# A change to a kernel

A Trainium2 kernel in raw Bass. Each change is traced through the code before it is run; then its result is given, and at the end why.

## The inputs

The reference program's inputs, by name, type and shape:

~~~text
x: float32 [8, 128, 128]
ctx_1024: float32 [8, 120, 128]
L0_attn_Wqkv: float32 [384, 128]
L0_attn_Wg: float32 [16, 128]
L0_attn_bg: float32 [16]
L0_attn_Wb: float32 [16, 128]
L0_attn_bb: float32 [16]
L0_attn_Wout: float32 [128, 128]
L0_xattn_Wq: float32 [128, 128]
L0_xattn_bq: float32 [128]
L0_xattn_Wk: float32 [128, 128]
L0_xattn_bk: float32 [128]
L0_xattn_Wv: float32 [128, 128]
L0_xattn_bv: float32 [128]
L0_xattn_Wo: float32 [128, 128]
L0_xattn_bo: float32 [128]
L0_ffn_W1: float32 [128, 512]
L0_ffn_b1: float32 [512]
L0_ffn_quantum_phases: float32 [512]
L0_ffn_quantum_weights_real: float32 [512]
L0_ffn_quantum_weights_imag: float32 [512]
L0_ffn_W2: float32 [512, 128]
L0_ffn_b2: float32 [128]
L1_attn_W_in: float32 [128, 512]
L1_attn_b_in: float32 [512]
L1_attn_W_x: float32 [256, 32]
L1_attn_b_x: float32 [32]
L1_attn_W_dt: float32 [256, 256]
L1_attn_b_dt: float32 [256]
L1_attn_W_out: float32 [256, 128]
L1_attn_b_out: float32 [128]
L1_attn_A_log: float32 [256, 16]
L1_attn_D_param: float32 [256]
L1_xattn_gamma_media: float32 [128]
L1_xattn_beta_media: float32 [128]
L1_xattn_gamma_lat: float32 [128]
L1_xattn_beta_lat: float32 [128]
L1_xattn_Wq: float32 [128, 1024]
L1_xattn_bq: float32 [1024]
L1_xattn_Wkv: float32 [128, 2048]
L1_xattn_bkv: float32 [2048]
L1_xattn_Wo: float32 [1024, 128]
L1_xattn_bo: float32 [128]
L1_ffn_W_r: float32 [128, 128]
L1_ffn_W_k: float32 [128, 128]
L1_ffn_W_v: float32 [128, 128]
L1_ffn_mu_r: float32 [128]
L1_ffn_mu_k: float32 [128]
~~~

## The kernel

This version passes the check below. Parts that the changes do not touch are left out, as marked.

~~~python
from contextlib import ExitStack
import numpy as np
import concourse.bass as bass
from concourse import mybir
F32 = mybir.dt.float32
BF16 = mybir.dt.bfloat16
ALU = mybir.AluOpType
ACT = mybir.ActivationFunctionType
AX = mybir.AxisListType
P = 128
B, T, D = 8, 128, 128
BT = B * T
HB = B // 2
BANK = 512
H, DH = 16, 8
# ... lines 16 to 18 left out
TC = 120
NM = TC // 16
NK = NM * 16
FF = 512
NF = FF // P
DI = 256
NH = DI // P
NS = 16
XH = 8
# ... lines 28 to 32 left out
PACKS = {
    "first": [("w_qkvgb", 3 * D + 2 * H), ("gate_bias", 2), ("xT", BT), ("ident", P)],
# ... lines 35 to 37 left out
    "late": [("w1", FF), ("b1", NF), ("theta", NF), ("w_re", NF), ("w_im", NF), ("w2", NF * D), ("w_in", 2 * DI),
             ("b_in", 2 * NH), ("w_x", NH * 2 * NS), ("w_dt", NH * DI), ("b_dt", NH), ("w_out", NH * D),
             ("a_log", NH * NS), ("d_skip", NH), ("b_x", 1), ("g_lat", 1), ("be_lat", 1), ("g_med", 1), ("be_med", 1),
             ("w_r", D), ("w_k", D), ("w_v", D), ("mu_r", 1), ("mu_k", 1),
             ("pick", 2 * NS)],
}
ROWS = ["bo0", "b2", "b_out", "bo1", "g_lat", "be_lat"]
RIDES = {
    "ctx_root": ("square", B - 1),
    "k_ps": ("square", B),
    "ctx_back": ("v_turned", 1),
    "y_back": ("gates_turned", 1),
    "kend_ps": ("norm_root", 2),
    "u_first": ("gates", 2),
    "w_ps": ("qkv_even", B // 2),
    "mean_rstd": ("gate_factor", 1),
    "inverse5": ("ctx_var", 1),
# ... lines 55 to 60 stand in the diff
    for name, n in PACKS[pack]:
        out[name] = (at, n)
        at += n
    return out, at
def decoder(nc, first, x, early, context, fold, late, rows, out):
    with ExitStack() as ctx:
        sems = {}
        def S(name):
            name = RIDES[name][0] if name in RIDES else name
            if name not in sems:
                sems[name] = ctx.enter_context(nc.semaphore(name))
            return sems[name]
        def after(name, n):
            return S(name), RIDES[name][1] + n
# ... lines 75 to 77 left out
        for pack in PACKS:
            cols, n = columns(pack)
            tiles[pack] = sb(f"{pack}_in", [P, n])
            for name, (at, w) in cols.items():
                where[name] = (pack, at, w)
        def W(name):
            pack, at, w = where[name]
            return tiles[pack][:, at:at + w]
        row_in = sb("rows_in", [P, len(ROWS), D])
        pick = sb("pick_wide", [3 * 2 * NS, NS, P], BF16)
        ident = W("ident")
# ... lines 89 to 91 left out
        key0 = sb("key0", [P, B, NK])
        val0 = sb("val0", [P, B, D])
        kvT = sb("kvT", [P, B, KV])
        kv_ctx = sb("kv_ctx", [P, B, D])
        kv_lat = sb("kv_lat", [P, B, D])
        fold_qk = sb("fold_qk", [P, XH, D])
        fold_vo = sb("fold_vo", [P, XH, D])
# ... lines 99 to 113 left out
        neg_a = sb("neg_a", [P, NH, NS])
        arena = sb("arena", [P, 27000])
        ps = ctx.enter_context(nc.psum_tensor("ps", [P, 8 * BANK], F32))
# ... lines 117 to 124 left out
        def halves(n, g):
            return ORDER.index((n, g)) + 1
# ... lines 127 to 133 left out
        def bank(k, n=1):
            return ps[:, k * BANK:(k + n) * BANK]
# ... lines 136 to 139 left out
        A = Arena()
# ... lines 141 to 143 left out
        A.at = 0
        sub_t = A(NC * 2 * DH * C)
        solved = A.at
        A.at = 0
        u_terms = A(2 * C * DH * (DH + 1)).rearrange("p (n i t j) -> p n i t j", n=2, t=C, i=DH)
        s_terms = A(2 * DH * DH * (C + 1)).rearrange("p (n i j t) -> p n i j t", n=2, i=DH, j=DH)
        A.at = max(A.at, solved)
# ... lines 151 to 154 left out
        A.at = end
# ... lines 156 to 171 left out
        NR = NC // 2
        gram = A.at
# ... lines 174 to 188 left out
        A = Arena()
# ... lines 190 to 196 left out
        A = Arena()
        u4 = A(NH * BT).rearrange("p (n t) -> p n t", n=NH)
        gz = A(NH * BT).rearrange("p (n t) -> p n t", n=NH)
        dt = A(NH * BT).rearrange("p (n t) -> p n t", n=NH)
        dtu = A(NH * BT).rearrange("p (n t) -> p n t", n=NH)
        bc_parts = A(BT // 2).bitcast(BF16)
        diag_d = A(NH * P).rearrange("p (n c) -> p n c", n=NH)
        late_q = A.at
        bc_f = A(BT)
        bc_r = A(BT)
        HW = BT // 2
        NFADE, NBUF = 6, 4
        fade = A(NFADE * HW).rearrange("p (n t) -> p n t", n=NFADE)
        hist_at = A.at
        hist = A(NBUF * HW).rearrange("p (n t) -> p n t", n=NBUF)
        seen = A(NBUF * HW).rearrange("p (n t) -> p n t", n=NBUF)
        c_wide = A(NBUF * HW).rearrange("p (n t) -> p n t", n=NBUF)
        dt_e = A(NH * BT).rearrange("p (n t) -> p n t", n=NH)
        dt_l = A(3 * HW).rearrange("p (n t) -> p n t", n=3)
        yg = dt_e
        s3_ang = arena[:, hist_at:hist_at + NF * BT].rearrange("p (n t) -> p n t", n=NF)
        s3_t = c_wide.rearrange("p n t -> p (n t)").rearrange("p (n t) -> p n t", n=2)
        s3_act = [tile.rearrange("p n t -> p (n t)").rearrange("p (f t) -> p f t", f=NF) for tile in (dt_e, gz)]
        NK4 = NH * NS
        NQ = 2 * NK4
        EARLY = 4
        c_rows = nc.dram_tensor("c_rows_dram", (NS, BT), F32).ap()
        def cols(g):
            return slice(g * HW, (g + 1) * HW)
        def at_step(q):
# ... lines 227 to 232 stand in the diff
            return bank((0, 5, 0, 6)[m])
        def c_ready(q):
            return S(f"c_wide{q % NBUF}"), 16 * (q // NBUF + 1)
        NU = 4 * B
        CTX_BANKS = (4, 6)
        QUERY_STEPS = [NK4 + k for k in (12, 13, 14, 16, 17, 22, 24, 26)]
        folded = [tiles["fold"][:, k * HW:(k + 1) * HW] for k in range(4)]
        lower = [arena[:, late_q + k * HW:late_q + (k + 1) * HW] for k in range(4)]
        s5_q = [folded + lower,
                [arena[:, 2 * NH * BT + k * HW:2 * NH * BT + (k + 1) * HW] for k in range(XH)]]
        s5_p = A(2 * 2 * KV).rearrange("p (n h k) -> p n h k", n=2, h=2)
        s5_pT = A(2 * 512).rearrange("p (n i) -> p n i", n=2)
        s5_z = W("xT").rearrange("p (n i) -> p n i", n=4)
# ... lines 246 to 282 left out
        def _(sp):
# ... lines 284 to 286 left out
            sp.dma_start(kv_ctx[0:TC], context).then_inc(S("ctx_in"), 16)
# ... lines 288 to 292 left out
            for g in range(2):
                sp.wait_ge(S("xdbl"), g + 1)
                sp.dma_start(c_rows[:, cols(g)], bc_f[NS:2 * NS, cols(g)]).then_inc(S(f"c_stored{g}"), 16)
                for q in range(g * NK4, (g + 1) * NK4):
# ... lines 297 to 299 left out
                    sp.dma_start(c_wide[:, q % NBUF], c_rows[q % NS, cols(g)].partition_broadcast(P)).then_inc(S(f"c_wide{q % NBUF}"), 16)
# ... lines 301 to 305 left out
        def _(ve):
# ... lines 307 to 364 left out
            for n, dst in ((0, K), (1, Q)):
                h = slice(n * T, (n + 1) * T)
                if n:
                    ve.wait_ge(*after("ctx_root", 1))
# ... lines 369 to 383 left out
            ve.wait_ge(*after("k_ps", 1))
            Kc = K.rearrange("p (c t) j -> p c t j", t=C)
            Kp = k_ps.rearrange("p (c t) j -> p c t j", t=C)
            at, rows_k = 0, []
# ... lines 388 to 400 left out
            ve.wait_ge(*after("w_ps", 1))
# ... lines 402 to 409 left out
            ve.wait_ge(*after("kend_ps", 1))
# ... lines 411 to 418 left out
            for c in range(NC):
                ut, st = u_terms[:, c % 2], s_terms[:, c % 2]
                if c == 0:
                    ve.wait_ge(*after("u_first", 1))
                if c == NC - NP:
                    ve.wait_ge(*after("w_ps", 2))
# ... lines 425 to 456 left out
            def key_rows(n):
                ve.wait_ge(S("key0_mm"), n + 1)
                stt(key0[:, n * HB:(n + 1) * HB],
                    bank(n)[:, 0:HB * TC].rearrange("p (b t) -> p b t", b=HB)[:, :, 0:NK], W("bk0"),
                    W("mask_k").unsqueeze(1).to_broadcast([P, HB, NK]), ALU.add, ALU.mult).then_inc(S("key0"), 1)
            def value_rows(n):
                ve.wait_ge(S("val0_mm"), n + 1)
                tt(val0[0:NK, n * HB:(n + 1) * HB], bank(6 + n)[0:NK].rearrange("p (b c) -> p b c", b=HB),
                   W("mask_v")[0:NK].unsqueeze(1).to_broadcast([NK, HB, D]), ALU.mult).then_inc(S("val0"), 1)
# ... lines 466 to 469 left out
            ve.wait_ge(S("o_rows_mm"), DH)
# ... lines 471 to 525 left out
            def last_fraction(m):
                ve.wait_ge(S("angle"), 7 + m)
                ve.wait_ge(S("fraction"), 2 + m)
                at = slice(m * 512, (m + 1) * 512)
                whole, turns = s3_t[:, 1, at], s3_ang[:, 3, at]
# ... lines 531 to 546 left out
            def b_left(g):
                ve.wait_ge(S("xdbl"), g + 1)
                ve.wait_ge(S("bc_high"), g + 1)
                return tt(bc_r[32:64, cols(g)], bc_f[0:32, cols(g)], bc_parts[0:32, cols(g)], ALU.subtract)
            def b_low(g):
                tt(bc_parts[64:96, cols(g)], bc_r[32:64, cols(g)], bc_parts[32:64, cols(g)],
                   ALU.subtract).then_inc(S("bc_parts"), 1)
            h0 = cols(0)
            ve.wait_ge(S("dt_exp"), 1)
            then(ts(dtu[:, 0, h0], bank(4), 1.0, None, ALU.add))
            stt(dtu[:, 0, h0], dtu[:, 0, h0], 1.0, bank(4), ALU.subtract, ALU.subtract).then_inc(S("dt_lost"), 1)
            b_left(0).then_inc(S("bc_left"), 1)
            ve.wait_ge(S("bc_left"), 1)
            then(nc.vector.tensor_copy(bc_parts[32:64, h0], bc_r[32:64, h0]))
            b_low(0)
            ve.wait_ge(S("dt_lost"), 1)
            ve.wait_ge(S("dt_relu"), 1)
            then(tt(dt[:, 0, h0], bank(0), dtu[:, 0, h0], ALU.subtract))
            ve.wait_ge(S("dt_log"), 1)
            tt(dt[:, 0, h0], bank(5), dt[:, 0, h0], ALU.add).then_inc(S("dt"), 1)
# ... lines 567 to 572 stand in the diff
                    ve.wait_ge(S("dtu_ready"), q // NS)
# ... lines 574 to 580 stand in the diff
                                             ALU.mult, ALU.add).then_inc(S("scan"), 1)
            def gate_turned(m):
                ve.wait_ge(*after("y_back", m + 1))
                ve.wait_ge(S("gz"), m + 1)
                at = cols(m // 2)
                tt(yg[:, m % 2, at], y_back(m), gz[:, m % 2, at], ALU.mult).then_inc(S("y_gated"), 1)
            def variances(g):
                h = slice(g * HB, (g + 1) * HB)
                statistics(range(g * HB, (g + 1) * HB), sbuf_rows(0))
# ... lines 590 to 608 left out
            for q in range(NQ):
# ... lines 610 to 618 left out
                if q == 21:
                    ve.wait_ge(*after("bc_mid", 1))
# ... lines 621 to 716 left out
        def _(po):
# ... lines 718 to 756 left out
            at = 0
# ... lines 758 to 781 left out
            for c in range(NC):
# ... lines 783 to 788 left out
                if c < NC - 1:
                    if c:
                        po.wait_ge(S("u_ready"), 2 * c)
                    else:
                        po.wait_ge(*after("u_first", 1))
# ... lines 794 to 842 left out
            for n in range(NH):
                ts(diag_d[:, n], ident, W("d_skip")[:, n:n + 1], None, ALU.mult).then_inc(S("diag_d"), 1)
# ... lines 845 to 851 left out
            def softplus(m, part):
# ... lines 853 to 869 left out
                if part == 5:
                    po.wait_ge(S("dt"), m + 1)
                    tt(kept_of(m), dt_of(m), u4[:, m % 2, cols(m // 2)], ALU.mult).then_inc(S("dtu_ready"), 1)
# ... lines 873 to 889 left out
            for q in range(NQ - 1):
# ... lines 891 to 900 left out
                if q == NK4 + 9:
                    po.wait_ge(S("fold_bo_sum"), 1)
                    tt(fold_bo[:], fold_bo[:], row_in[:, ROWS.index("bo1")], ALU.add).then_inc(S("fold_bo"), 1)
# ... lines 904 to 936 left out
        def _(ac):
            act = nc.scalar.activation
            tables = [0]
            def table_of(function):
                if tables[0]:
                    ac.wait_ge(S("table"), tables[0])
                act(table[:], ident[:, 0:1], function, bias=float(function == ACT.Ln)).then_inc(S("table"), 1)
                tables[0] += 1
            def columns_out(n, g):
                ac.wait_ge(S("turned"), (n - 1) * B + HB * (g + 1))
                act(xcol[:, g * HB:(g + 1) * HB], turned_bank(n, g).rearrange("p (b t) -> p b t", b=HB),
                    ACT.Copy).then_inc(S("xcol"), 1)
            def squared(b):
                act(sq[:, :, b], qkvt[:, 0:2 * DH, b], ACT.Square).then_inc(S("square"), 1)
            for b in range(0, B, 2):
                ac.wait_ge(S("qkv_mm"), b + 1)
                act(qkvt[:, :, b], bank(b)[:, 0:3 * D + 2 * H].rearrange("p (n h) -> p n h", h=H), ACT.Copy).then_inc(S("qkv_even"), 1)
# ... lines 954 to 973 left out
            act(k_ps, K, ACT.Copy).then_inc(S("k_ps"), 1)
            ac.wait_ge(S("w_start"), 1)
            ac.wait_ge(S("beta_v"), 1)
            act(w_ps[:, own], X[:, own, :, DH:], ACT.Copy).then_inc(S("w_ps"), 1)
            ac.wait_ge(S("late_in"), 16)
            act(pick[:], W("pick")[0:96, 0:NS].unsqueeze(2).to_broadcast([96, NS, P]), ACT.Copy).then_inc(S("pick"), 1)
            for g in range(2):
                ac.wait_ge(S("fold_qk_mm"), 4 * (g + 1))
                act(fold_qk[:, 4 * g:4 * g + 4], bank(6 + g).rearrange("p (h c) -> p h c", h=4), ACT.Copy).then_inc(S("fold_qk"), 1)
            ac.wait_ge(S("ctx_rstd"), 1)
            for b in range(B):
                act(kv_ctx[0:TC, b], kv_ctx[0:TC, b], ACT.Identity, bias=cmean_rstd[0:TC, b:b + 1],
                    scale=crstd[0:TC, b:b + 1]).then_inc(S("ctx_norm"), 1)
            ac.wait_ge(S("low_ready"), 1)
            ac.wait_ge(S("k_end"), 1)
            act(kend_ps, Kend.rearrange("p c t j -> p c j t"), ACT.Copy).then_inc(S("kend_ps"), 1)
            def raw_scores(t):
                k, n = (6, NC * t * (t + 1) // 2) if t < C - 1 else (7, 0)
                ac.wait_ge(S("att_mm"), 1 if t < C - 1 else 2)
                act(att[:, :, t, 0:t + 1], bank(k)[:, n:n + NC * (t + 1)].rearrange("p (c i) -> p c i", i=t + 1),
                    ACT.Copy).then_inc(S("att_raw"), 1)
            ac.wait_ge(S("cleared"), 4)
            ac.wait_ge(S("solved"), 1)
            act(U[:, 0], v_ps[:, 0].rearrange("p t i -> p i t"), ACT.Copy).then_inc(S("u_first"), 1)
            act(X[:, 1:NC - NP, :, 0:DH], v_ps[:, 1:NC - NP], ACT.Copy).then_inc(S("u_first"), 1)
            def outputs_out(g):
                n = (NR - g * NTAIL) * C
                ac.wait_ge(S("o_mm"), NR * (g + 1) - g * NTAIL)
                act(osb.rearrange("p (i t) -> p i t", i=DH)[:, :, g * NR * C:g * NR * C + n],
                    bank(6 + g)[:, 0:n * DH].rearrange("p (t i) -> p i t", i=DH), ACT.Copy).then_inc(S("osb"), 1)
            for c in range(NC - 1):
                if c == NC - 2:
                    outputs_out(0)
                if c == 1:
                    ac.wait_ge(*after("u_first", 2))
                if c == NC - NP - 1:
                    ac.wait_ge(S("solved_last"), 1)
                    act(w_lent, X[:, lent, :, DH:], ACT.Copy).then_inc(S("w_ps"), 1)
                if c:
                    if c >= 3:
                        ac.wait_ge(S("u_ready"), 2 * (c - 2))
                    act(u_terms[:, c % 2, :, :, DH], X[:, c, :, 0:DH].rearrange("p t i -> p i t"), ACT.Copy).then_inc(S("u0_laid"), 1)
# ... lines 1016 to 1018 left out
                act(s_terms[:, c % 2, :, :, C], state[:, c], ACT.Copy, scale=gcum[:, c, C - 1:C]).then_inc(S("s_laid"), 1)
# ... lines 1020 to 1022 left out
            act(u_terms[:, (NC - 1) % 2, :, :, DH], X[:, NC - 1, :, 0:DH].rearrange("p t i -> p i t"), ACT.Copy).then_inc(S("u0_laid"), 1)
# ... lines 1024 to 1026 left out
            act(ot[:, 512:].rearrange("p (n i) -> p n i", i=DH),
                bank(6, 2).rearrange("p (i n) -> p n i", i=DH)[:, P // 2:], ACT.Copy).then_inc(S("o_rows_second"), 1)
            ac.wait_ge(S("o_cols_mm"), 2 * HB)
            act(otT[:, 512:], bank(5), ACT.Copy).then_inc(S("o_cols_second"), 1)
# ... lines 1031 to 1033 left out
            def exponentials0(g):
                e = s2_e[:, g * HB * NK:(g + 1) * HB * NK]
                ac.wait_ge(S("score0_shift"), g + 1)
                act(e, e, ACT.Exp, scale=float(DH) ** -0.5).then_inc(S("exp0"), 1)
            def turned0(g):
                ac.wait_ge(S("probT0_mm"), HB * (g + 1))
                act(s2_pT[0:NK, g * 512:(g + 1) * 512], bank(4 + g)[0:NK], ACT.Copy).then_inc(S("probT0"), 1)
            def mixed0(g):
                ac.wait_ge(S("o0_mm"), HB * (g + 1))
                act(s2_oT[:, g * 512:(g + 1) * 512], bank(g), ACT.Identity, bias=W("bv0")).then_inc(S("o0"), 1)
# ... lines 1044 to 1053 left out
            act(na, na, ACT.Copy, scale=-1.0).then_inc(S("neg_a"), 1)
# ... lines 1055 to 1060 left out
            def angle(k, blocks=(0, 1)):
                for m in blocks:
                    f = 2 * (k % 2) + m
                    ac.wait_ge(S("hid_mm"), 2 * k + m + 1)
                    act(s3_ang[:, k, m * 512:(m + 1) * 512], bank(s3_banks[k] + m), ACT.Identity,
                        bias=s3_bias[:, f:f + 1], scale=0.1 / TWO_PI).then_inc(S("angle"), 1)
# ... lines 1067 to 1072 left out
            def sine(k):
                ac.wait_ge(S("fraction"), k + 1)
                act(s3_ang[:, k], s3_ang[:, k], ACT.Sin, scale=-2 * PI_F).then_inc(S("sine"), 1)
# ... lines 1076 to 1091 left out
            for m in range(2):
                ac.wait_ge(S("turned"), 2 * B + 2 * (m + 1))
                act(xcol[:, 2 * m:2 * m + 2], bank(4 - 3 * m)[:, 0:2 * T].rearrange("p (b t) -> p b t", b=2),
                    ACT.Copy).then_inc(S("xcol"), 1)
            def inner(n, g, k):
                ac.wait_ge(S("u_mm"), NH * g + n + 1)
                act(u4[:, n, cols(g)], bank(k), ACT.Silu, bias=W("b_in")[:, n:n + 1]).then_inc(S("u_in"), 1)
            def gate_in(n, g, k):
                ac.wait_ge(S("z_mm"), NH * g + n + 1)
                act(gz[:, n, cols(g)], bank(k), ACT.Silu, bias=W("b_in")[:, NH + n:NH + n + 1]).then_inc(S("gz"), 1)
            def rows_b(g, k):
                ac.wait_ge(S("xdbl_mm"), g + 1)
                act(bc_f[0:32, cols(g)], bank(k)[0:32], ACT.Identity, bias=W("b_x")[0:32]).then_inc(S("xdbl"), 1)
                act(bc_parts[0:32, cols(g)], bank(k)[0:32], ACT.Identity, bias=W("b_x")[0:32]).then_inc(S("bc_high"), 1)
# ... lines 1106 to 1111 left out
            def step_exp(m, dst):
                ac.wait_ge(S("dt_abs"), m + 1)
                act(dst, dst, ACT.Exp, scale=-1.0).then_inc(S("dt_exp"), 1)
# ... lines 1115 to 1117 left out
            def block_of(tile, m):
                return tile[:, m % 2, cols(m // 2)]
            def fading(q):
                g, n, s = at_step(q)
                if s == 0:
                    ac.wait_ge(S("dt"), q // NS + 1)
                if q >= NFADE:
                    ac.wait_ge(S("scan"), q - NFADE + 1)
                act(fade[:, q % NFADE].rearrange("p (b t) -> p b t", t=T)[:, :, 1:],
                    dt[:, n, cols(g)].rearrange("p (b t) -> p b t", t=T)[:, :, 1:], ACT.Exp,
                    scale=neg_a[:, n, s:s + 1]).then_inc(S("fade"), 1)
            for n in range(NH):
# ... lines 1130 to 1144 left out
            def latents_out(g):
                ac.wait_ge(S("turned"), 3 * B + HB * (g + 1))
                act(kvT[:, g * HB:(g + 1) * HB, TC:], bank(6 + g).rearrange("p (b t) -> p b t", b=HB), ACT.Identity,
                    bias=W("be_lat"), scale=W("g_lat")).then_inc(S("kvT_lat"), 1)
            def query_out(g, h):
                ac.wait_ge(S("q5_mm"), g * XH + h + 1)
                act(s5_q[g][h], query_bank(g, h), ACT.Identity,
                    bias=fold_bq[:, h:h + 1], scale=float(D) ** -0.5).then_inc(S("q5"), 1)
# ... lines 1153 to 1159 left out
            def turned_out(u):
# ... lines 1161 to 1163 left out
                act(s5_pT[:, u % 2], turned5_bank(u), ACT.Copy).then_inc(S("probT5"), 1)
            def mixed_out(u):
                ac.wait_ge(S("z5_mm"), u + 1)
                if u >= 4:
                    ac.wait_ge(S("y5_part"), u - 3)
                act(s5_z[:, u % 4], mixed5_bank(u), ACT.Copy).then_inc(S("z5"), 1)
            def y_out(m):
                ac.wait_ge(S("seen_used"), (m + 1) * NS)
                act(yg[:, m % 2, cols(m // 2)], y_bank(m), ACT.Copy).then_inc(S("y0_out"), 1)
            def scaled5(u):
                ac.wait_ge(*after("inverse5", u + 1))
# ... lines 1175 to 1180 stand in the diff
            for q in range(NQ):
                if q == 0:
                    step_abs(1, 6, block_of(dt_e, 1))
                    step_relu(1, 6, block_of(dt, 1))
                if q == 1:
                    step_exp(1, block_of(dt_e, 1))
                if q == 3:
                    for k in range(2):
                        ac.wait_ge(S("fold_vo_mm"), 4 * (k + 1))
# ... lines 1190 to 1195 stand in the diff
                    inner(1, 1, 5)
                    table_of(ACT.Exp)
                if q == 15:
                    step_abs(2, 6, block_of(dt_e, 2))
                    step_relu(2, 6, block_of(dt, 2))
                if q == 16:
                    step_exp(2, block_of(dt_e, 2))
                if q == 17:
                    rows_b(1, 7)
                if q == 19:
                    ac.wait_ge(S("bc_left"), 2)
                    act(bc_parts[32:64, cols(1)], bc_r[32:64, cols(1)], ACT.Copy).then_inc(S("bc_mid"), 1)
# ... lines 1208 to 1212 left out
                if q % NS == 2 and q > NS:
                    y_out(q // NS - 1)
# ... lines 1215 to 1222 left out
                if q in (29, 30):
                    k = q - 29
                    ac.wait_ge(S("ctxT5_mm"), HB * (k + 1))
                    act(kvT[:, k * HB:(k + 1) * HB, 0:TC], bank(CTX_BANKS[k]).rearrange("p (b t) -> p b t", b=HB)[:, :, 0:TC],
                        ACT.Identity, bias=W("be_med"), scale=W("g_med")).then_inc(S("kvT_ctx"), 1)
                if q in (32, 33):
                    k = q - 32
                    ac.wait_ge(*after("ctx_back", HB * (k + 1)))
                    act(kv_ctx[0:TC, k * HB:(k + 1) * HB], bank(CTX_BANKS[k])[0:TC].rearrange("p (b c) -> p b c", b=HB),
                        ACT.Copy).then_inc(S("kv_ctx"), 1)
                if q == NK4 + 3:
                    ac.wait_ge(S("fold_bo_mm"), 1)
                    act(fold_bq[:], bank(7)[:, 0:XH], ACT.Copy, scale=float(D) ** -0.5).then_inc(S("fold_bq"), 1)
                    act(fold_bo[:], bank(7)[:, D:2 * D], ACT.Copy).then_inc(S("fold_bo_sum"), 1)
                if q == NK4 + 7:
                    ac.wait_ge(*after("mean_rstd", 1))
                    for b in range(HB):
                        act(xrow[:, 0, b], bank(4)[:, b * D:(b + 1) * D], ACT.Identity, bias=mean_rstd[:, b:b + 1],
                            scale=rstd[:, b:b + 1]).then_inc(S("normed"), 1)
                if q == NK4 + 9:
                    ac.wait_ge(S("lat_rstd"), 1)
                    ac.wait_ge(S("normed"), normed(4, HB))
                    for b in range(HB):
                        act(kv_lat[:, b], xrow[:, 0, b], ACT.Copy, scale=lat_rstd[:, b:b + 1]).then_inc(S("normed"), 1)
                if q == NK4 + 11:
                    latents_out(0)
                if q in QUERY_STEPS:
                    query_out(0, QUERY_STEPS.index(q))
# ... lines 1251 to 1277 left out
            def columns6_out(part):
                first, last = PARTS[part]
                ac.wait_ge(S("turned"), 4 * B + last)
                act(xpad[:, first:last, 1:], bank(turned6[part])[:, 0:(last - first) * T].rearrange("p (b t) -> p b t", t=T),
                    ACT.Copy).then_inc(S("xpad"), 1)
# ... lines 1283 to 1289 left out
            def tanh6(part):
                first, last = PARTS[part]
                ac.wait_ge(S("r6_mm"), last)
                act(gate6[:, first * T:last * T], bank(turned6[part])[:, 0:(last - first) * T], ACT.Tanh,
                    scale=0.5).then_inc(S("recept"), 1)
# ... lines 1295 to 1320 left out
        def _(pe):
            mm, turn = nc.tensor.matmul, nc.tensor.transpose
            xT = W("xT").rearrange("p (b t) -> p b t", b=B)
# ... lines 1324 to 1326 left out
            def turn_half(n, g):
                for b in range(g * HB, (g + 1) * HB):
                    pe.wait_ge(S("normed"), normed(n, b + 1))
                    turn(turned_bank(n, g)[:, b % HB * T:(b % HB + 1) * T], xrow[:, n % 2, b], ident).then_inc(S("turned"), 1)
            pe.wait_ge(S("first_in"), 16)
            for b in range(B):
                if b == HB:
                    pe.wait_ge(S("second_in"), 16)
                mm(bank(b)[:, 0:3 * D + 2 * H], xT[:, b], W("w_qkvgb"), start=True, stop=True).then_inc(S("qkv_mm"), 1)
# ... lines 1336 to 1358 left out
            for h in range(XH):
                mm(bank(6, 2)[:, h * D:(h + 1) * D], fq[:, h], fk[:, h], start=True, stop=True).then_inc(S("fold_qk_mm"), 1)
# ... lines 1361 to 1376 left out
            pe.wait_ge(*after("u_first", 2))
            for c in range(0, NC - NTAIL, 4):
# ... lines 1379 to 1385 left out
                at = c % NR * C * DH
# ... lines 1387 to 1402 left out
            for i in range(DH):
                turn(bank(6, 2)[:, i * P:(i + 1) * P], osb[:, i * T:(i + 1) * T], ident).then_inc(S("o_rows_mm"), 1)
            def turn_outputs(g):
                for b in range(g * HB, (g + 1) * HB):
                    turn(bank(4, 2)[:, b * T:(b + 1) * T], ot[:, b * D:(b + 1) * D], ident).then_inc(S("o_cols_mm"), 1)
# ... lines 1408 to 1425 left out
            def query0(g):
                pe.wait_ge(S("xcol"), g + 1)
                mm(bank(g), W("wq0"), xcol[:, g * HB:(g + 1) * HB], start=True, stop=True).then_inc(S("q0_mm"), 1)
            def scores0(g):
                pe.wait_ge(S("q0"), g + 1)
                pe.wait_ge(S("val0"), g + 1)
# ... lines 1432 to 1434 left out
            def turn_probabilities0(g):
                pe.wait_ge(S("prob0"), g + 1)
                for b in range(g * HB, (g + 1) * HB):
                    turn(bank(4, 2)[0:NK, b * T:(b + 1) * T], s2_p[:, b * NK:(b + 1) * NK], ident).then_inc(S("probT0_mm"), 1)
            def mix0(g):
                pe.wait_ge(S("probT0"), g + 1)
# ... lines 1441 to 1443 left out
            def project2(g):
                pe.wait_ge(S("o0"), g + 1)
# ... lines 1446 to 1449 left out
            pe.wait_ge(S("key0"), 2)
# ... lines 1451 to 1468 left out
            def hidden(k, blocks=(0, 1)):
                g = k // 2
                pe.wait_ge(S("xcol"), 2 + g + 1)
                for m in blocks:
                    f = 2 * (k % 2) + m
                    mm(bank(s3_banks[k] + m), W("w1")[:, f * P:(f + 1) * P], xcol[:, g * HB:(g + 1) * HB],
                       start=True, stop=True).then_inc(S("hid_mm"), 1)
            def project3(g, k):
                for first in (0, 2):
                    pe.wait_ge(*((S("act3"), first + 2) if g == 0 else after("act3_second", first + 2)))
                    for b in range(g * HB, (g + 1) * HB):
                        for f in (first, first + 1):
                            ins = mm(bank(k)[:, b % HB * D:(b % HB + 1) * D], s3_act[g][:, f, b % HB * T:(b % HB + 1) * T], w2[:, f],
# ... lines 1482 to 1494 left out
            def project4(n, g, k, sem):
                mm(bank(k), W("w_in")[:, n * P:(n + 1) * P], xcol[:, g * HB:(g + 1) * HB],
                   start=True, stop=True).then_inc(S(sem), 1)
            for b in range(HB):
                pe.wait_ge(S("normed"), normed(3, b + 1))
                turn(bank(4 - b // 2 * 3)[:, b % 2 * T:(b % 2 + 1) * T], xrow[:, 1, b], ident).then_inc(S("turned"), 1)
            for m in range(2):
                pe.wait_ge(S("xcol"), 5 + m)
                for n in range(NH):
                    ins = mm(bank(4 + n)[:, 2 * m * T:2 * (m + 1) * T], W("w_in")[:, n * P:(n + 1) * P], xcol[:, 2 * m:2 * m + 2],
                             start=True, stop=True)
                    if m:
                        ins.then_inc(S("u_mm"), 1)
            wx = W("w_x").rearrange("p (n s) -> p n s", n=NH)
            wdt = W("w_dt").rearrange("p (n d) -> p n d", n=NH)
            def narrow(g, k, n):
                return mm(bank(k)[0:32], wx[:, n], u4[:, n, cols(g)], start=(n == 0), stop=(n == NH - 1))
            def steps(m, k, n):
                return mm(bank(k), wdt[:, n, m % 2 * P:(m % 2 + 1) * P], u4[:, n, cols(m // 2)], start=(n == 0), stop=(n == NH - 1))
            pe.wait_ge(S("gated"), 6)
            for n in range(NH):
                pe.wait_ge(S("u_in"), n + 1)
# ... lines 1517 to 1519 left out
            for n in range(NH):
                ins = narrow(0, 2, n)
            ins.then_inc(S("xdbl_mm"), 1)
            residual_in(3, 1, 7)
            project3(1, 7)
            def widen_b(q):
                g, n, s = at_step(q)
                if q == 2:
                    pe.wait_ge(S("dt"), 1)
                if q >= 3:
# ... lines 1530 to 1536 stand in the diff
                       start=(b == 0), stop=False)
            def accumulate(p):
                if p == NQ - 1:
                    pe.wait_ge(S("read_last"), 1)
                else:
                    pe.wait_ge(S("read_out"), p + 1)
                last = p % NS == NS - 1
                for b in range(HB):
                    ins = mm(y_bank(p // NS)[:, b * T:(b + 1) * T], seen[:, p % NBUF, b * T:(b + 1) * T], ident,
                             is_transpose=True, start=False, stop=last and b == HB - 1)
                ins.then_inc(S("seen_used"), 1)
            def turn_back(m):
                pe.wait_ge(S("y0_out"), m + 1)
                for b in range(HB):
                    at = (m // 2 * HB + b) * T
                    ins = turn(y_back(m)[:, b * T:(b + 1) * T], yg[:, m % 2, at:at + T], ident)
                ins.then_inc(S("y_back"), 1)
            wo = W("w_out").rearrange("p (n c) -> p n c", n=NH)
            fold_v, fold_o = fv, fo
            def output4(g, k, batches, landed=False):
                pe.wait_ge(S("y_gated"), NH * (g + 1))
                for b in batches:
                    for n in range(NH):
                        ins = mm(bank(k)[:, b * D:(b + 1) * D], yg[:, n, (g * HB + b) * T:(g * HB + b + 1) * T], wo[:, n],
                                 start=(n == 0 and not landed),
                                 stop=(n == NH - 1 and (not landed or b == batches[-1])))
                    ins.then_inc(S("projected"), 1)
            def turn_latents(g):
                for b in range(g * HB, (g + 1) * HB):
                    pe.wait_ge(S("normed"), normed(7, b + 1))
                    turn(bank(6, 2)[:, b * T:(b + 1) * T], kv_lat[:, b], ident).then_inc(S("turned"), 1)
            def query(g, h):
# ... lines 1569 to 1573 left out
                mm(query_bank(g, h), fold_qk[:, h], kvT[:, g * HB:(g + 1) * HB, TC:], start=True, stop=True).then_inc(S("q5_mm"), 1)
            def similar(u):
# ... lines 1576 to 1581 left out
                for i in range(2):
                    ins = mm(sim_bank(u)[:, i * 256:i * 256 + KV], s5_q[b // HB][h + i][:, b % HB * T:(b % HB + 1) * T], kvT[:, b],
                             start=True, stop=True)
                ins.then_inc(S("sim"), 1)
            def turn_probabilities(u):
# ... lines 1587 to 1593 left out
                for h in range(2):
                    turn(turned5_bank(u)[0:TC, h * T:(h + 1) * T], s5_p[:, u % 2, h, 0:TC], ident)
                    ins = turn(turned5_bank(u)[:, (2 + h) * T:(3 + h) * T], s5_p[:, u % 2, h, TC:], ident)
                ins.then_inc(S("probT5_mm"), 1)
            def mix_context(u):
# ... lines 1599 to 1605 left out
                mm(mixed5_bank(u), kv_ctx[0:TC, b], s5_pT[0:TC, u % 2, 0:2 * T], start=True, stop=False)
                mm(mixed5_bank(u), kv_lat[:, b], s5_pT[:, u % 2, 2 * T:], start=False, stop=True).then_inc(S("z5_mm"), 1)
            def output5(u):
                b, h = u // 4, 2 * (u % 4)
                pe.wait_ge(S("z5"), u + 1)
                if u == 0:
                    pe.wait_ge(S("y0_out"), 4)
                    pe.wait_ge(S("fold_vo"), 2)
                if h == 0 and b:
                    pe.wait_ge(S("y5_out"), b)
                for i in range(2):
                    ins = mm(out5_bank(b), s5_z[:, u % 4, i * T:(i + 1) * T], fold_vo[:, h + i],
                             start=(h + i == 0), stop=(h + i == XH - 1))
                ins.then_inc(S("y5_part"), 1)
            def turn6(part):
                first, last = PARTS[part]
                for b in range(first, last):
                    pe.wait_ge(S("normed"), normed(5, b + 1))
                    turn(bank(turned6[part])[:, (b - first) * T:(b - first + 1) * T], xrow[:, 1, b], ident).then_inc(S("turned"), 1)
            def mix6(part):
                first, last = PARTS[part]
                pe.wait_ge(*after("w_mixed", 4))
                pe.wait_ge(S("xpad"), part + 2)
                k6 = bank(key6[part])[:, 0:(last - first) * T]
                mm(k6, w_now[:, 0], xpad[:, first:last, 1:], start=True, stop=False)
                mm(k6, w_prev[:, 0], xpad[:, first:last, 0:T], start=False, stop=True).then_inc(S("k6_mm"), 1)
                for b in range(first, last):
                    r6 = bank(turned6[part])[:, (b - first) * D:(b - first + 1) * D]
                    mm(r6, xpad[:, b, 1:], w_now[:, 1], start=True, stop=False)
                    mm(r6, xpad[:, b, 0:T], w_prev[:, 1], start=False, stop=True).then_inc(S("r6_mm"), 1)
            def out6(part):
                first, last = PARTS[part]
                pe.wait_ge(S("k_act"), part + 1)
                for b in range(first, last):
                    mm(bank(key6[part])[:, (b - first) * D:(b - first + 1) * D], kact[:, b * T:(b + 1) * T], W("w_v"),
                       start=True, stop=True).then_inc(S("kv_mm"), 1)
            pe.wait_ge(S("bc_parts"), 1)
            pe.wait_ge(S("pick"), 1)
            pe.wait_ge(S("xdbl"), 1)
            widen_b(0)
            widen_b(1)
            for n in range(NH):
                ins = steps(1, 6, n)
            ins.then_inc(S("dt_mm"), 1)
            stay_awake(4, 3)
            pe.wait_ge(S("diag_d"), NH)
            for q in range(NQ):
                if q + 2 < NQ:
                    widen_b(q + 2)
                if q >= 2:
                    p = q - 2
                    if p % NS == 0:
                        skip_term(p // NS % NH, p // NK4)
                    accumulate(p)
                if q in (1, 2):
                    for h in range(4 * (q - 1), 4 * q):
                        mm(bank(4, 2)[:, h * D:(h + 1) * D], fold_v[:, h], fold_o[:, h], start=True, stop=True).then_inc(S("fold_vo_mm"), 1)
# ... lines 1663 to 1673 stand in the diff
                if q in (12, 13):
                    ins = steps(2, 6, q - 12)
                    if q == 13:
                        ins.then_inc(S("dt_mm"), 1)
                if q in (14, 15):
                    ins = narrow(1, 7, q - 14)
                    if q == 15:
                        ins.then_inc(S("xdbl_mm"), 1)
                if q in (17, 18):
# ... lines 1683 to 1685 left out
                if q == 20:
                    pe.wait_ge(S("dt_relu"), 3)
                    project4(NH, 0, 6, "z_mm")
                if q == 21:
                    pe.wait_ge(S("bc_high"), 2)
                    project4(NH + 1, 0, 7, "z_mm")
                if q == 22:
                    pe.wait_ge(S("y0_out"), 1)
                    project4(NH, 1, 0, "z_mm")
                if q == 23:
                    pe.wait_ge(S("dt_relu"), 4)
                    project4(NH + 1, 1, 4, "z_mm")
# ... lines 1698 to 1700 left out
                if q in (28, 29):
                    k = q - 28
                    for i in range(HB):
                        turn(bank(CTX_BANKS[k])[:, i * T:i * T + TC], kv_ctx[0:TC, k * HB + i],
                             ident[0:TC, 0:TC]).then_inc(S("ctxT5_mm"), 1)
                if q in (31, 32):
                    k = q - 31
                    pe.wait_ge(S("kvT_ctx"), k + 1)
                    for i in range(HB):
                        turn(bank(CTX_BANKS[k])[0:TC, i * D:(i + 1) * D], kvT[:, k * HB + i, 0:TC],
                             ident).then_inc(S("ctx_back"), 1)
                if NK4 - 1 <= q < NK4 + 3:
                    for h in range(2 * (q - NK4 + 1), 2 * (q - NK4 + 2)):
                        mm(bank(7)[:, h:h + 1], fk[:, h], W("bq1")[:, h:h + 1], start=(h == 0), stop=False)
                        last = mm(bank(7)[:, D:2 * D], W("bv1")[:, h:h + 1].to_broadcast([P, P]), fo[:, h],
# ... lines 1716 to 1722 left out
                if q == NK4 + 4:
                    pe.wait_ge(S("kv_ctx"), 2)
# ... lines 1725 to 1730 left out
                if q + 1 in QUERY_STEPS:
                    query(0, QUERY_STEPS.index(q + 1))
# ... lines 1733 to 1740 left out
                if q == NK4 + 22:
                    pe.wait_ge(S("y_gated"), NH + 1)
# ... lines 1743 to 1797 left out
def layout(i):
# ... lines 1799 to 1811 left out
    v = {
# ... lines 1813 to 1835 left out
        "pick": tall(np.tile(np.eye(2 * NS, dtype=np.float32), (3, 1))),
# ... lines 1837 to 1857 left out
~~~

## The check

Each version is built for the chip and then run in the instruction-level simulator with its race detector on. The run must end, and the outputs must be finite and agree with the reference within bounds. A version can fail by a data race, a semaphore race, a deadlock, NaN or inf, wrong values, a read of memory that it has not written, or a refusal by the build. The simulator fills memory that was never written with NaN and refuses most reads of bytes that still belong to an earlier tile.

## Change 1, to the kernel above

~~~diff
--- before.py
+++ after.py
@@ -55,6 +55,9 @@
     "bc_mid": ("theta_sin", 1),
     "w_mixed": ("one_minus_mu", 2),
     "act3_second": ("gated", 2 * NF),
+    "u_turned": ("o_rows_mm", DH),
+    "u_copied": ("probT0", 2),
+    "u_scaled": ("o0", 2),
 }
 def columns(pack):
     at, out = 0, {}
@@ -227,6 +230,12 @@
             return q // NK4, q % NK4 // NS, q % NS
         def chain(q):
             return bank(1 + q % 3)
+        TURNED = (10, 13, 15, 21, 30, NK4 + 6, NK4 + 8)
+        uT = val0[:].rearrange("p b c -> p (b c)")[:, 0:HW]
+        bT = key0[:].rearrange("p b n -> p (b n)")[:, 0:HB * 2 * NS].rearrange("p (b s) -> p b s", b=HB)
+        u_scaled = W("xT").rearrange("p (n t) -> p n t", n=2)
+        def drives(q):
+            return q + 1 - sum(k <= q for k in TURNED)
         def y_bank(m):
             return bank(5 if m % 2 else 0)
         def y_back(m):
@@ -567,6 +576,8 @@
             ve.wait_ge(S("dt"), 1)
             then(tt(dtu[:, 0, h0], dt[:, 0, h0], u4[:, 0, h0], ALU.mult))
             def drive_of(q):
+                if q in TURNED:
+                    return
                 g, n, s = at_step(q)
                 ve.wait_ge(S("b_mm"), q + 1)
                 if s == 0 and q:
@@ -574,7 +585,10 @@
                 tt(chain(q), dtu[:, n, cols(g)], chain(q), ALU.mult).then_inc(S("drive"), 1)
             def scan_of(q):
                 ve.wait_ge(S("fade"), q + 1)
-                ve.wait_ge(S("drive"), q + 1)
+                if q in TURNED:
+                    ve.wait_ge(S("b_mm"), q + 1)
+                else:
+                    ve.wait_ge(S("drive"), drives(q))
                 if q >= NBUF:
                     ve.wait_ge(S("read_out"), q - NBUF + 1)
                 nc.vector.tensor_tensor_scan(hist[:, q % NBUF], fade[:, q % NFADE], chain(q), 0.0,
@@ -1175,6 +1189,18 @@
                 for h in range(2):
                     ins = act(s5_p[:, u % 2, h], s5_p[:, u % 2, h], ACT.Copy, scale=s5_rden[:, u % 2, h:h + 1])
                 ins.then_inc(S("prob5"), 1)
+            def turned_u(m, k):
+                ac.wait_ge(*after("u_turned", m + 1))
+                act(uT, bank(k), ACT.Copy).then_inc(S("u_copied"), 1)
+            def turned_b(k):
+                act(bT, bank(k)[:, 0:HB * 2 * NS].rearrange("p (b s) -> p b s", b=HB), ACT.Copy)
+            def scaled_u(q):
+                k, s = TURNED.index(q), q % NS
+                if k >= 2:
+                    ac.wait_ge(S("b_mm"), TURNED[k - 2] + 1)
+                for b in range(HB):
+                    ins = act(u_scaled[:, k % 2, b * T:(b + 1) * T], uT[:, b * T:(b + 1) * T], ACT.Copy, scale=bT[:, b, s:s + 1])
+                ins.then_inc(S("u_scaled"), 1)
             def ahead(q):
                 return min(2 * q + 3, q + 5) if q < 25 else max(29, q + 3)
             faded = 3
@@ -1190,6 +1216,20 @@
                         act(fold_vo[:, 4 * k:4 * k + 4], bank(4 + k).rearrange("p (h c) -> p h c", h=4), ACT.Copy).then_inc(S("fold_vo"), 1)
                 if q == 5:
                     columns_out(3, 1)
+                if q == 6:
+                    ac.wait_ge(*after("u_turned", 1))
+                    turned_b(4)
+                    turned_u(0, 5)
+                if q == 17:
+                    turned_u(1, 5)
+                if q == NK4 + 2:
+                    ac.wait_ge(*after("u_turned", 3))
+                    turned_b(6)
+                    turned_u(2, 4)
+                for q_u, q_drive in zip((7, 10, 12, 18, 27, NK4 + 3, NK4 + 5), TURNED):
+                    if q == q_u:
+                        ac.wait_ge(S("u_copied"), RIDES["u_copied"][1] + at_step(q_drive)[0] * NH + at_step(q_drive)[1] + 1)
+                        scaled_u(q_drive)
                 if q == 8:
                     step_log(1, dt_l[:, 0], block_of(dt_e, 1))
                     inner(0, 1, 4)
@@ -1530,7 +1570,23 @@
                     pe.wait_ge(S("scan"), q - 2)
                 if q == NK4:
                     pe.wait_ge(S("bc_parts"), 2)
-                mm(chain(q), pick[:, s], bc_parts[0:96, cols(g)], start=True, stop=True).then_inc(S("b_mm"), 1)
+                if q in TURNED:
+                    k = TURNED.index(q)
+                    pe.wait_ge(*after("u_scaled", k + 1))
+                    for b in range(HB):
+                        ins = turn(chain(q)[:, b * T:(b + 1) * T], u_scaled[:, k % 2, b * T:(b + 1) * T], ident)
+                    ins.then_inc(S("b_mm"), 1)
+                else:
+                    mm(chain(q), pick[:, s], bc_parts[0:96, cols(g)], start=True, stop=True).then_inc(S("b_mm"), 1)
+            def turn_b(g, k):
+                for b in range(HB):
+                    turn(bank(k)[:, b * 2 * NS:(b + 1) * 2 * NS], bc_f[0:2 * NS, (g * HB + b) * T:(g * HB + b + 1) * T],
+                         ident[0:2 * NS, 0:2 * NS])
+            def turn_u(m, k):
+                for b in range(HB):
+                    at = (m // 2 * HB + b) * T
+                    ins = turn(bank(k)[:, b * T:(b + 1) * T], dtu[:, m % 2, at:at + T], ident)
+                ins.then_inc(S("u_turned"), 1)
             def skip_term(n, g):
                 for b in range(HB):
                     mm(y_bank(n)[:, b * T:(b + 1) * T], u4[:, n, (g * HB + b) * T:(g * HB + b + 1) * T], diag_d[:, n],
@@ -1663,11 +1719,29 @@
                 if q == 4:
                     pe.wait_ge(S("dt_relu"), 2)
                     turn_half(3, 1)
-                if q == 6:
+                if q == 5:
+                    pe.wait_ge(S("fold_vo"), 2)
+                    pe.wait_ge(S("drive"), 1)
+                    turn_b(0, 4)
+                    turn_u(0, 5)
+                if q == 16:
+                    pe.wait_ge(S("u_in"), 2 * NH)
+                    pe.wait_ge(S("dtu_ready"), 1)
+                    turn_u(1, 5)
+                if q == 18:
+                    pe.wait_ge(*after("u_copied", 2))
+                if q == NK4 + 1:
+                    pe.wait_ge(S("kv_ctx"), 2)
+                    pe.wait_ge(S("dtu_ready"), 2)
+                    turn_b(1, 6)
+                    turn_u(2, 4)
+                if q == NK4 + 4:
+                    pe.wait_ge(*after("u_copied", 3))
+                if q == 7:
                     pe.wait_ge(S("xcol"), 7)
-                    pe.wait_ge(S("fold_vo"), 2)
-                if q in (6, 7):
-                    project4(q - 6, 1, q - 2, "u_mm")
+                    pe.wait_ge(*after("u_copied", 1))
+                    for n in range(NH):
+                        project4(n, 1, 4 + n, "u_mm")
                 if q == 12:
                     pe.wait_ge(S("u_in"), 2 * NH)
                     pe.wait_ge(S("dt_relu"), 2)
~~~

### Trace

1. The diff, in order.
- RIDES: "u_turned" rides o_rows_mm at base 8 (DH), "u_copied" rides probT0 at base 2, "u_scaled" rides o0 at base 2.
- Steps 10, 13, 15, 21, 30, 38 and 40 become TURNED. uT lies in val0 (512 columns), bT in key0 (128 columns), u_scaled in xT (two halves of 512). `drives(q)` counts drive increments.
- VectorE: `drive_of` skips TURNED; `scan_of` waits b_mm there and drives(q) elsewhere.
- ScalarE: `turned_u` and `turned_b` read banks 5, 4, 6 and write uT, bT; `scaled_u` writes u_scaled.
- TensorE: `widen_b` turns u_scaled into chain(q) for TURNED; `turn_b` and `turn_u` write banks 4, 5, 6. Both project4 calls now stand at q 7, and waits on u_copied are added at q 7, q 18 and NK4 + 4.

2. Rides. o_rows_mm reaches 8 from the eight turns, and later increments come from the same engine. probT0 gets 2 from `turned0`, then 3, 4, 5 from `turned_u`, all on ScalarE. o0 gets 2 from `mixed0`, then 3 to 9. The waits `after("u_scaled", k + 1)` ask for 3 to 9. Each value has one producer.

3. Values. turn_u gives [t, channel] per batch, and turn_b gives [128, 32] per batch from bc_f[0:32] with a 32 by 32 identity. scaled_u multiplies by bT[:, b, s], and s < 16 selects the B rows. The second turn gives [channel, t] of u times B, which is what drive_of would have produced. Sizes: 4·32 = 128 of key0's 8·112 = 896 columns, and 512 of val0's 1024. These fit.

4. Drive counts. drives(9) = 10, drives(11) = 12 − 1 = 11, drives(16) = 17 − 3 = 14. The increments skip steps 10, 13 and 15, so the counts match. The `if s == 0 and q` wait falls at 16, 32 and 48, none of them TURNED. Closed.

5. Is uT or bT rewritten under a reader? scaled_u for 15 runs at ScalarE q 12, before turned_u(1) at q 17. TensorE's turn_u(1) also follows widen_b(15), which waited for u_scaled count 3 above base. The third copy follows widen_b(30) likewise. scaled_u's wait is 2 + g·2 + n + 1 = 3, 4, 5 for blocks 0, 1, 2, matching the copies. turned_b has no increment, but it stands before turned_u on ScalarE, which the Trainium skill's PSUM page calls a strict FIFO queue. Closed.

6. u_scaled halves. k = 2 waits b_mm 11, so the turn of step 10 has read half 0. k = 3 waits 14, and k = 6 waits TURNED[4] + 1 = 31. Closed. s5_z shares xT. Its first write follows z5_mm, which needs the query matrices from steps 44 onward, later than widen_b(40) at TensorE q 38.

7. Deadlock? widen_b(10) is issued at TensorE q 8 and needs ScalarE q 7, which needs turn_u(0) at TensorE q 5. Step 13 is issued at q 11 and needs ScalarE q 10, which passes inner(0, 1, 4) at q 8, fed by project4 at q 7. Step 21 is issued at q 19 and needs ScalarE q 18. Step 30 is issued at q 28 and needs ScalarE q 27. Step 38 is issued at q 36 and needs ScalarE q 35. Step 40 is issued at q 38 and needs ScalarE q 37. ScalarE's look-ahead fades at q 17 reach about step 22 and wait for scan 17, fed by widen_b(16) at TensorE q 14. No cycle shows.

8. Banks at q 5 and 7. Before turn_b(0, 4) and turn_u(0, 5), TensorE waits fold_vo 2, so ScalarE has emptied banks 4 and 5. "drive" 1 covers the dtu write. Before project4 reuses both banks, `pe.wait_ge(*after("u_copied", 1))` covers both copies by queue order. Closed.

9. Banks at q 33. kv_ctx 2 closes ScalarE's reads of banks 4 and 6, and dtu_ready 2 covers dtu of block 2. Bank reuse from q 36 is behind u_copied 3 above base. The lines for q 36 are partly left out, but the wait stands ahead of them.

10. Bank 5 at q 16. `pe.wait_ge(S("u_in"), 2 * NH)` closes the earlier read of bank 5, and dtu_ready 1 covers the operand. turn_u(1, 5) writes it, and ScalarE reads all of bank 5 at its q 17. Who writes bank 5 next? `y_bank(m)` is bank 5 for odd m, so block 1's sum starts there at p = 16, which is TensorE q = 18.

11. The body at q = 18 runs in this order: `widen_b(20)`; then p = 16, `p % NS == 0`, `skip_term(1, 0)`, whose matmul writes `y_bank(1)`, bank 5, with start=(b == 0); then `accumulate(16)`; and only after these, further down the same trip, `if q == 18: pe.wait_ge(*after("u_copied", 2))`. The guard stands behind the write it should precede.

12. Does another wait order ScalarE's copy before skip_term(1, 0)? widen_b(20) waits for scan 18. That scan needs fade 18, i.e. fading(17), which ScalarE's look-ahead reaches around its q 12 (12 + 5 = 17), five trips before turned_u(1, 5). accumulate(15) at q 17 waits for read_out 16, which rests on scan 16 and is earlier still. Turned step 21's wait on u_scaled comes in widen_b(21) at q 19, too late. skip_term has no wait inside, and diag_d was waited for before the loop. Three lines under `if q in (17, 18)` and parts of VectorE's loop are left out. A link through b_left(1), which needs rows_b(1, 7) after the copy, would need b_left(1) ahead of scan 17; the printed lines do not place it.

13. What the overlap means: ScalarE's Copy reads bank 5 on all partitions while TensorE may write it. The Trainium skill's PSUM page says such an access of one bank and quadrant by two engines is a collision that the hardware does not arbitrate. If ScalarE came late, uT would also hold the skip term. The detector needs an ordering, and none is printed.

14. Weighing. Counts, layouts, halves and cross-engine progress hold. The one open access is skip_term(1, 0) into bank 5 against turned_u(1, 5), with the wait one statement group too late. It would be met before any value comparison. The forecast is a data race on PSUM bank 5. The doubt is an ordering hidden in left-out lines.

Verdict before the run: it fails with a data race (chance of passing: 22 in 100).

### Result

The version failed with a data race.

~~~text
PsumBankConflict: PSUM bank conflict (core 0): PE WRITE(ps) and the earlier Activation READ(ps) both use PSUM bank 5, partitions 0-31, and nothing orders them: the earlier instruction is Activation instruction #201 and engine PE is only synchronized with Activation instructions through #193.
Prior Instruction I-2848 : ACT Activation wait:S[o_rows_mm]>=10 out=[dt.float32@val0_set:[[1024, 128], [1, 512]]] in=[dt.float32@ps_set+2560:[[4096, 128], [1, 512]], 0, 1, 0] func=ActivationFunctionType.Copy  update:S[probT0]++1
Current Instruction I-4025 :  PE Matmult out=[dt.float32@ps_set+2560:[[4096, 128], [1, 128]]] in=[dt.float32@arena_set+8832:[[27000, 128], [1, 128]], dt.float32@arena_set+1024:[[27000, 128], [1, 128]]] start_tensor_calc=True stop_tensor_calc=False tile_size=(128, 128) tile_position=(0, 0) 
~~~

## Trying a fix

Step 11 found it: Activation instruction #201, I-2848, is `turned_u(1, 5)` reading bank 5 (wait 10 = 8 + 2). PE's I-4025 is `skip_term(1, 0)`, synchronized only through #193. The `u_copied` wait must precede that write, so it moves directly in front.

~~~diff
--- before.py
+++ after.py
@@ -1712,4 +1712,6 @@
                     p = q - 2
                     if p % NS == 0:
+                        if p == NS:
+                            pe.wait_ge(*after("u_copied", 2))
                         skip_term(p // NS % NH, p // NK4)
                     accumulate(p)
@@ -1729,6 +1731,4 @@
                     pe.wait_ge(S("dtu_ready"), 1)
                     turn_u(1, 5)
-                if q == 18:
-                    pe.wait_ge(*after("u_copied", 2))
                 if q == NK4 + 1:
                     pe.wait_ge(S("kv_ctx"), 2)
~~~

At p = 16 TensorE now waits for probT0 count 4 before writing bank 5, so the copy is ordered first. The copy needs turn_u(1, 5) from trip 16, and its look-ahead fades need scans whose chains were issued by trip 18, so no cycle shows. The waits at q 7 and NK4 + 4 already precede the printed reuses. The doubt is a later fault in left-out lines, around the borrowed key0, val0 and xT. Chance of passing: 77 in 100.

The patched version passed the check.

The run confirms that the moved wait orders the copy before the bank's next writer, and the simulator reported no further fault; the patched version was not run on a chip. The patch cures the fault and keeps all of the change. It gives up only the overlap of the copy with block 1's first matmuls, which was the race itself.

## Why change 1 failed

A wait in the writing engine that is to order a PSUM bank's earlier reader protects it only if it stands before the next write in that engine's order; the need to order two engines there comes from the message and the Trainium skill's PSUM page. Before the change the last reader was `inner(1, 1, 5)`, covered by the `u_in` wait at q 12.

On a chip (not run) an overlap would raise PSUM_COLLISION and mostly corrupt the read, by that page. A matmul landing before a late copy would leave the skip term in uT. Timing may hide both, but the hazard is real.

The trace in hindsight. The forecast was right and the cause is the one reported. Steps 10 and 11 decided it, and both hold. The message settles the doubt in step 12: no left-out line, `b_left(1)` included, orders the copy before the matmul. Steps 7, 9 and 12 rested partly on left-out lines. The patched version, which only moves the wait, supports steps 4 to 9 in the simulator, including no deadlock and no other race. The trace named no second fault.

To carry over. When a change lends a PSUM bank to a short-lived result inside a software-pipelined loop, find the next writer by its delayed index (here p = q − 2) and check that a guarding wait stands before it in the writing engine's order, earlier in the same trip or in an earlier trip, or that another chain of waits orders the reader first. Being in the same trip is not enough.
